# A change to a kernel

A Trainium2 kernel in raw Bass. Each change is traced through the code before it is run; then its result is given, and at the end why.

## The inputs

From the reference program:

~~~python
kernel_name = 'mk_cond_seq_d4_seqx_r8_79cba3'
~~~

The reference program's inputs, by name, type and shape:

~~~text
x: float32 [32, 128, 144]
cond_1152: float32 [32, 144]
L0_cond_P: float32 [144, 64]
L0_cond_W: float32 [2016, 144]
L0_cond_b: float32 [2016]
L1_cond_qkv_w: float32 [144, 432]
L1_cond_qkv_b: float32 [432]
L1_cond_proj_w: float32 [144, 144]
L1_cond_proj_b: float32 [144]
L1_cond_fc1_w: float32 [144, 576]
L1_cond_fc1_b: float32 [576]
L1_cond_fc2_w: float32 [576, 144]
L1_cond_fc2_b: float32 [144]
L1_cond_ada_w: float32 [144, 864]
L1_cond_ada_b: float32 [864]
L2_cond_g1: float32 [1]
L2_cond_g2: float32 [1]
L2_cond_qkv_w: float32 [432, 144]
L2_cond_qkv_b: float32 [432]
L2_cond_qg: float32 [1]
L2_cond_kg: float32 [1]
L2_cond_proj_w: float32 [144, 144]
L2_cond_proj_b: float32 [144]
L2_cond_fc1_w: float32 [576, 144]
L2_cond_fc1_b: float32 [576]
L2_cond_fc2_w: float32 [144, 576]
L2_cond_fc2_b: float32 [144]
L2_cond_ada_w: float32 [864, 144]
L2_cond_ada_b: float32 [864]
L3_cond_w_adaln: float32 [144, 864]
L3_cond_b_adaln: float32 [864]
L3_cond_w_qkv: float32 [144, 432]
L3_cond_b_qkv: float32 [432]
L3_cond_w_proj: float32 [144, 144]
L3_cond_b_proj: float32 [144]
L3_cond_w_gate: float32 [144, 4]
L3_cond_w1: float32 [4, 144, 576]
L3_cond_b1: float32 [4, 576]
L3_cond_w2: float32 [4, 576, 144]
L3_cond_b2: float32 [4, 144]
~~~

## The kernel

This version passes the check below. Parts that the changes do not touch are left out, as marked.

~~~python
from contextlib import ExitStack
import numpy as np
import concourse.bass as bass
from concourse import mybir
F32 = mybir.dt.float32
BF16 = mybir.dt.bfloat16
F32R = mybir.dt.float32r
ACT = mybir.ActivationFunctionType
ALU = mybir.AluOpType
AX = mybir.AxisListType
P = 128
B = 32
T = 128
D = 144
DT = D - P
# ... lines 16 to 20 left out
R = 64
# ... lines 22 to 38 left out
def program(nc, t):
    ctx = ExitStack()
    with ctx:
# ... lines 42 to 45 left out
        bank = [ctx.enter_context(nc.psum_tensor(f"bank{i}", [P, 512], F32)) for i in range(8)]
        x_all = sb("x_all", [P, B, D])
        ident = sb("ident", [P, P])
        identb = sb("identb", [P, P], BF16)
        w_main = [sb(f"w_main{l}", [P, MAIN_W[l]]) for l in range(L)]
        w_tail = [sb(f"w_tail{l}", [DT + 1, TAIL_W[l]]) for l in range(L)]
# ... lines 52 to 78 left out
        with adapter:
            def asb(name, shape, dt=F32):
                return adapter.enter_context(nc.sbuf_tensor(name, shape, dt))
            qt = asb("qt", [P, D])
            u0 = asb("u0", [P, R])
            u1 = asb("u1", [DT, R])
# ... lines 85 to 88 left out
            with ExitStack() as c:
# ... lines 90 to 97 left out
                sc1 = tsb("sc1", [DT + 1, B])
                ada0 = tsb("ada0", [P, L, 6 * D])
                ada1 = tsb("ada1", [DT + 1, L, 6 * D])
                adat0 = tsb("adat0", [P, L, 4, P])
                adat1 = tsb("adat1", [DT + 1, L, 4, P])
                sk0 = tsb("sk0", [P, R * R])
                sk1 = tsb("sk1", [DT + 1, R * R])
# ... lines 105 to 123 left out
                with nc.Block() as block:
                    @block.sync
                    def _(sp):
                        sp.dma_start(ident[:, :], t["ident"]).then_inc(consts_in, 16)
                        sp.dma_start(cond[:, :], t["cond"]).then_inc(cond_in, 16)
                        sp.dma_start(sign[:, :], t["sign"]).then_inc(consts_in, 16)
                        sp.dma_start(qt[0:R, :], t["pt"]).then_inc(consts_in, 16)
# ... lines 131 to 136 left out
                        sp.dma_start(x_all[:, :, :], t["x"].rearrange("b t d -> t b d")).then_inc(consts_in, 16)
# ... lines 138 to 148 left out
                    def _(act):
# ... lines 150 to 153 left out
                        for l in range(L):
                            act.dma_start(w_main[l][:, :], t[f"main{l}"]).then_inc(w_in[l], 16)
                            act.dma_start(w_tail[l][:, :], t[f"tail{l}"]).then_inc(w_in[l], 16)
                            act.dma_start(w_last[l][:, :], t[f"last{l}"]).then_inc(w_in[l], 16)
# ... lines 158 to 161 left out
                        for n in range(0, 8, 2):
                            act.wait_ge(raw_mm, n + 1)
                            nc.scalar.copy(araw[:, n * 512:(n + 1) * 512], bank[4 + n % 4][0:B, :]).then_inc(raw_ev_act, 1)
                    @block.vector
                    def _(dve):
# ... lines 167 to 171 left out
                        nc.vector.tensor_copy(identb[:, :], ident[:, :]).then_inc(ones_ready, 1)
                        dve.wait_ge(th_done, 1)
                        nc.vector.scalar_tensor_tensor(out=sil[:, :], in0=th[:, :], scalar=1.0, in1=cond[:, :], op0=ALU.add, op1=ALU.mult).then_inc(sil_done, 1)
# ... lines 175 to 177 left out
                        nc.vector.tensor_scalar(sc1[0:DT, :], bank[0][0:DT, B:2 * B], 0.5, None, ALU.mult).then_inc(sc_done, 1)
                        for which in range(4):
                            dve.wait_ge(ada_done, 1)
                            one = float(which % 2)
                            nc.vector.tensor_scalar(mod[:, :, which, :], bank[0][:, 0:L * 4 * B].rearrange("p (l w b) -> p l w b", l=L, w=4)[:, :, which, :], one, None, ALU.add).then_inc(mod_ev, 1)
                            nc.vector.tensor_scalar(modt[:, :, which, :], bank[1][:, 0:L * 4 * B].rearrange("p (l w b) -> p l w b", l=L, w=4)[:, :, which, :], one, None, ALU.add).then_inc(mod_ev, 1)
# ... lines 184 to 191 left out
                    def _(pe):
                        pe.wait_ge(sil_done, 1)
                        nc.tensor.transpose(bank[0][:, 0:B], sil[:, 0:P], ident[0:B, 0:B])
                        nc.tensor.transpose(bank[0][0:DT, B:2 * B], sil[:, P:D], ident[0:B, 0:B]).then_inc(sct_done, 1)
                        pe.wait_ge(sc_done, 2)
                        pe.wait_ge(ada_in, 64)
                        for l in range(L):
                            for w, col in enumerate((0, 1, 3, 4)):
# ... lines 200 to 203 left out
                                last = nc.tensor.matmul(bank[1][:, o:o + B], adat1[:, l, w, :], sc1[:, :], start=False, stop=True)
                        last.then_inc(ada_done, 1)
                        for g in range(L * 2):
# ... lines 207 to 209 left out
                            last = nc.tensor.matmul(bank[2 + g // 3][0:B, o:o + D], sc1[:, :], ada1[:, g // 2, col * D:(col + 1) * D], start=False, stop=True)
                            if g % 3 == 2:
                                last.then_inc(gate_mm, 3)
# ... lines 213 to 219 left out
            with ExitStack() as c:
# ... lines 221 to 252 left out
                for k in range(TERMS - 1, 0, -1):
                    for h in range(2):
                        units.append(((ident, ex), ey, y, z, 1 / k, h, len(units) - 1))
# ... lines 256 to 276 left out
                with nc.Block() as block:
# ... lines 278 to 298 left out
                    def _(act):
                        nc.scalar.mul(ey[:, :, :], ex[:, :, :], -1.0).then_inc(first_ev, 1)
                        nc.scalar.mul(ez[:, :, :], ex[:, :, :], 1 / TERMS).then_inc(first_ev, 1)
                        nc.scalar.mul(twice[:, :], ident[:, :], 2.0).then_inc(first_ev, 1)
# ... lines 303 to 312 left out
                        for l in range(L):
                            act.wait_ge(w_in[l], W_LOADED)
                            nc.scalar.copy(w_hi[l][:, :], w_raw[l][:, 0, :]).then_inc(hi_done, 1)
                            nc.scalar.copy(w_st[l][:, :], w_raw[l][:, 1, :]).then_inc(hi_done, 1)
                        act.wait_ge(unit_ev, len(units))
                    @block.tensor
                    def _(pe):
                        def part(u, q):
# ... lines 321 to 329 left out
                            for half in range(2):
                                rows = slice(half * R, (half + 1) * R)
                                mm = nc.tensor.matmul(dst[rows, q * R:(q + 1) * R], lhs[rows, h * HALF + q, :], ident[rows, rows] if rhs is None else rhs[rows, h * HALF + q, :],
                                                      start=added is None, stop=added is None or q == HALF - 1)
                            if q == HALF - 1:
                                mm.then_inc(unit_mm, 1)
                        for k in range(R):
                            for u, q in parts[k]:
                                part(u, q)
                            pe.wait_ge(reduced, k + 1)
                            nc.tensor.matmul(bank[k % 2][0:R, k:D], ident[0:R, k:k + 1].to_broadcast([R, R]), qa[:, k:D], start=True, stop=True).then_inc(row_done, 1)
                        for u, q in parts[R]:
                            part(u, q)
                        pe.wait_ge(back, 2 * R + 3)
                        nc.tensor.transpose(bank[0][:, 0:R], qt[0:R, 0:P], ident[0:R, 0:R])
                        nc.tensor.transpose(bank[0][0:DT, R:2 * R], qt[0:R, P:D], ident[0:R, 0:R]).then_inc(ut_mm, 1)
                    @block.vector
                    def _(dve):
                        nc.vector.tensor_copy(qa[:, :], qt[0:R, :]).then_inc(reduced, 1)
                        for k in range(R):
                            done = k * STEPS
                            v = vs[:, k, k:D]
                            dve.wait_ge(row_done, k + 1)
                            nc.vector.tensor_copy(v, bank[k % 2][0:R, k:D]).then_inc(chain, 1)
                            dve.wait_ge(chain, done + 1)
                            nc.vector.tensor_tensor(prod[:, k:D], v, qa[:, k:D], ALU.mult).then_inc(chain, 1)
                            nc.vector.tensor_scalar(half_sign, vs[:, k, k:k + 1], 0.0, 0.5, ALU.is_ge, ALU.subtract).then_inc(chain, 1)
                            dve.wait_ge(chain, done + 3)
                            nc.vector.tensor_reduce(dot, prod[:, k:D], AX.X, ALU.add).then_inc(chain, 1)
                            dve.wait_ge(chain, done + 4)
                            dve.wait_ge(nrm_done, k + 1)
                            nc.vector.scalar_tensor_tensor(out=signed, in0=nrm, scalar=2.0, in1=half_sign, op0=ALU.mult, op1=ALU.mult).then_inc(chain, 1)
                            dve.wait_ge(chain, done + 5)
                            nc.vector.tensor_tensor(vs[:, k, k:k + 1], vs[:, k, k:k + 1], signed, ALU.add).then_inc(chain, 1)
                            nc.vector.scalar_tensor_tensor(out=w, in0=qa[:, k:k + 1], scalar=signed, in1=dot, op0=ALU.mult, op1=ALU.add)
                            dve.wait_ge(chain, done + 6)
                            nc.vector.tensor_tensor(tt, vs[:, k, k:k + 1], signed, ALU.mult).then_inc(chain, 1)
                            dve.wait_ge(chain, done + 7)
                            nc.vector.reciprocal(inv_t[:, k:k + 1], tt).then_inc(chain, 1)
                            dve.wait_ge(chain, done + 8)
                            nc.vector.scalar_tensor_tensor(out=coef, in0=w, scalar=-1.0, in1=inv_t[:, k:k + 1], op0=ALU.mult, op1=ALU.mult).then_inc(back, 1)
                            dve.wait_ge(back, k + 1)
                            nc.vector.scalar_tensor_tensor(out=qa[:, k:D], in0=v, scalar=coef, in1=qa[:, k:D], op0=ALU.mult, op1=ALU.add).then_inc(reduced, 1)
                            dve.wait_ge(reduced, k + 2)
                        nc.vector.memset(qt[:, :], 0.0).then_inc(back, 1)
                        dve.wait_ge(back, R + 1)
                        nc.vector.tensor_copy(qt[0:R, 0:R], ident[0:R, 0:R]).then_inc(back, 1)
                        for i in range(R):
                            k = R - 1 - i
                            dve.wait_ge(back, R + 2 + i)
                            nc.vector.tensor_tensor(prod[:, k:D], vs[:, k, k:D], qt[0:R, k:D], ALU.mult).then_inc(chain, 1)
                            dve.wait_ge(chain, i * 3 + (R * STEPS + 1))
                            nc.vector.tensor_reduce(dot, prod[:, k:D], AX.X, ALU.add).then_inc(chain, 1)
                            dve.wait_ge(chain, i * 3 + (R * STEPS + 2))
                            nc.vector.scalar_tensor_tensor(out=coef, in0=dot, scalar=-1.0, in1=inv_t[:, k:k + 1], op0=ALU.mult, op1=ALU.mult).then_inc(chain, 1)
                            dve.wait_ge(chain, i * 3 + (R * STEPS + 3))
                            nc.vector.scalar_tensor_tensor(out=qt[0:R, k:D], in0=vs[:, k, k:D], scalar=coef, in1=qt[0:R, k:D], op0=ALU.mult, op1=ALU.add).then_inc(back, 1)
                        dve.wait_ge(back, 2 * R + 2)
                        nc.vector.tensor_copy(qt[R:P, :], qt[0:R, :]).then_inc(back, 1)
                        dve.wait_ge(ut_mm, 1)
                        nc.vector.tensor_copy(u0[:, :], bank[0][:, 0:R]).then_inc(ut_mm, 1)
                        nc.vector.tensor_copy(u1[:, :], bank[0][0:DT, R:2 * R]).then_inc(ut_mm, 1)
                        dve.wait_ge(ut_mm, 3)
            with ExitStack() as c:
                def tsb(name, shape, dt=F32):
                    return c.enter_context(nc.sbuf_tensor(name, shape, dt))
                def tsem(name):
                    return c.enter_context(nc.semaphore(name))
                xc = tsb("xc", [P, 2, 2, D])
                yc = tsb("yc", [P, 2, R])
                xt0 = tsb("xt0", [P, 2, 2 * T])
                xt1 = tsb("xt1", [DT, 2, 2 * T])
                zt = tsb("zt", [P, 2, T])
                bm = tsb("bm", [P, 2, D])
                staged = tsem("staged")
                xt_mm = tsem("xt_mm")
                xt_done = tsem("xt_done")
                z_mm = tsem("z_mm")
                z_done = tsem("z_done")
                rot_mm = tsem("rot_mm")
                x_done = tsem("x_done")
# ... lines 411 to 416 stand in the diff
                        def stage(q, u):
                            nc.gpsimd.tensor_copy(xc[:, u, :, :], x_all[:, bass.ds(q * 2, 2), :]).then_inc(staged, 1)
                            nc.gpsimd.tensor_copy(yc[:, u, :], ew[:, q, :]).then_inc(staged, 1)
                        stage(0, 0)
                        stage(1, 1)
                        with nc.gpsimd.Fori(1, PAIRS // 2) as i:
                            for u in range(2):
                                pool.wait_ge(ones_ready, 1)
                                pool.wait_ge(x_done, i * 2 - 1 + u)
                                stage(i * 2 + u, u)
                    @block.tensor
                    def _(pe):
                        with nc.tensor.Fori(0, PAIRS // 2) as i:
                            for u in range(2):
# ... lines 431 to 454 stand in the diff
                        with nc.scalar.Fori(0, PAIRS // 2) as i:
# ... lines 456 to 475 stand in the diff
                                nc.vector.bn_stats(stats[:, 0, :], x_all[:, n * 2, :])
                                nc.vector.bn_stats(stats[:, 1, :], x_all[:, n * 2 + 1, :]).then_inc(st_done, 1)
                                dve.wait_ge(ones_ready, 1)
                                dve.wait_ge(st_done, n + 1)
                                nc.vector.bn_aggr(aggr[:, 0, :], stats[:, 0, :])
                                nc.vector.bn_aggr(aggr[:, 1, :], stats[:, 1, :]).then_inc(var_done, 1)
                                dve.wait_ge(var_done, n + 1)
                                nc.vector.tensor_copy(mean_all[:, bass.ds(n * 2, 2)], aggr[:, :, 0])
                                nc.vector.tensor_scalar(var_all[:, bass.ds(n * 2, 2)], aggr[:, :, 1], 1e-6, None, ALU.add).then_inc(rs_done, 1)
                        dve.wait_ge(rs_done, PAIRS)
        gate_all = sb("gate_all", [P, 2, B, D])
        with nc.Block() as block:
            @block.sync
            def _(sp):
                load_gates(sp, 0)
                load_gates(sp, 1)
            @block.gpsimd
            def _(pool):
                nc.gpsimd.tensor_tensor(rstd_all[:, :], var_all[:, :], mhalf[:, :].to_broadcast([P, B]), ALU.pow).then_inc(ones_ready, 1)
                pool.wait_ge(ones_ready, 6)
        def variance(dve, rms, both, b, done, ms, count):
            if rms:
                nc.vector.scalar_tensor_tensor(out=both[:, 1:2], in0=both[:, 0:1], scalar=both[:, 0:1], in1=both[:, 1:2], op0=ALU.mult, op1=ALU.add).then_inc(ms, 1)
                dve.wait_ge(ms, count + 1)
                nc.vector.tensor_scalar(var_all[:, bass.ds(b, 1)], both[:, 1:2], 1e-24 / D, None, ALU.max).then_inc(done, 1)
            else:
                nc.vector.tensor_copy(mean_all[:, bass.ds(b, 1)], both[:, 0:1])
                nc.vector.tensor_scalar(var_all[:, bass.ds(b, 1)], both[:, 1:2], 1e-6, None, ALU.add).then_inc(done, 1)
        with ExitStack() as c:
            def tsb(name, shape, dt=F32):
                return c.enter_context(nc.sbuf_tensor(name, shape, dt))
            turned = nc.dram_tensor("turned", [B, H, T, DH], F32, kind="Internal").ap()
            hn = tsb("h_hn", [P, 2, D])
            ht0 = tsb("h_ht0", [P, 2, T])
            ht1 = tsb("h_ht1", [DT + 1, 2, T])
            qkv = tsb("h_qkv", [P, 2, 3 * D])
            qk_prod = tsb("h_qk_prod", [P, H, H, DH])
            score = tsb("h_score", [P, 2, H, H])
            top = tsb("h_top", [P, H])
            prob = tsb("h_prob", [P, 2, H, H])
            rsum = tsb("h_rsum", [P, 2, H])
            pv_prod = tsb("h_pv_prod", [P, 2, H, H, DH])
            out_h = tsb("h_out", [P, 2, D])
            y = tsb("h_y", [P, 2, D])
            at0 = tsb("h_at0", [P, 2, T])
            at1 = tsb("h_at1", [DT + 1, 2, T])
            upd = tsb("h_upd", [P, 2, D])
            names = ("set hn_done ht_mm ht_done qkv_mm qkv_done qk_done score_done max_done sub_done exp_done sum_done rsum_done pv_done "
                     "pvsum_mm out_done turn_out turn_in y_mm y_done proj_mm upd_done x_new stat_done aggr_done var_new rstd_new").split()
            S = {k: sem("h_" + k) for k in names}
            b_tp, b_mm, b_sum, b_ty, b_pj = bank[0:5]
            def drive(eng, step):
                step(-1, 1, middle=False, sums=False, last=False)
                step(0, 0, sums=False, last=False)
                step(1, 1, last=False)
                step(2, 0)
                step(3, 1)
                with eng.Fori(0, (B - 6) // 2) as i:
                    step(i * 2 + 4, 0)
                    step(i * 2 + 5, 1)
                step(B - 2, 0)
                step(B - 1, 1, front=False)
                step(B, 0, front=False, middle=False)
                step(B + 1, 1, front=False, middle=False, sums=False)
            with nc.Block() as block:
                @block.tensor
                def _(pe):
                    def step(b, u, front=True, middle=True, sums=True, last=True):
                        w = 1 - u
                        if front:
                            pe.wait_ge(S["hn_done"], b + 2)
                            nc.tensor.transpose(b_tp[:, 0:T], hn[:, w, 0:P], ident[:, :])
                            nc.tensor.transpose(b_tp[0:DT, T:2 * T], hn[:, w, P:D], ident[:, :]).then_inc(S["ht_mm"], 1)
                        if sums:
                            pe.wait_ge(S["pv_done"], b)
                            if last:
                                pe.wait_ge(S["out_done"], b - 1)
                            for k in range(H):
                                mm = nc.tensor.matmul(b_sum[:, 0:D], ident[:, :], pv_prod[:, w, k, :, :].rearrange("p h d -> p (h d)"), start=(k == 0), stop=(k == H - 1))
                            mm.then_inc(S["pvsum_mm"], 1)
                        if last:
                            pe.wait_ge(S["turn_in"], (b - 1) * 16)
                            nc.tensor.transpose(b_ty[:, 0:T], y[:, u, 0:P], ident[:, :])
                            nc.tensor.transpose(b_ty[0:DT, T:2 * T], y[:, u, P:D], ident[:, :]).then_inc(S["y_mm"], 1)
                        if last:
# ... lines 561 to 575 left out
                def _(act):
                    def step(b, u, front=True, middle=True, sums=True, last=True):
                        w = 1 - u
                        if last:
                            act.wait_ge(S["y_mm"], b - 1)
                            nc.scalar.copy(at0[:, u, :], b_ty[:, 0:T]).then_inc(S["y_done"], 1)
                            nc.scalar.copy(at1[0:DT, u, :], b_ty[0:DT, T:2 * T]).then_inc(S["y_done"], 1)
# ... lines 583 to 585 left out
                        if front:
# ... lines 587 to 589 left out
                            nc.scalar.copy(qkv[:, w, :], b_mm[:, 0:3 * D]).then_inc(S["qkv_done"], 1)
                    drive(nc.scalar, step)
                @block.gpsimd
                def _(pool):
                    def step(b, u, front=True, middle=True, sums=True, last=True):
                        w = 1 - u
                        if middle:
                            pool.wait_ge(S["exp_done"], b + 1)
                            if sums and last:
# ... lines 599 to 601 left out
                        if last:
# ... lines 603 to 607 left out
                def _(sp):
                    def step(b, u, front=True, middle=True, sums=True, last=True):
# ... lines 610 to 618 left out
                def _(dve):
                    def step(b, u, front=True, middle=True, sums=True, last=True):
                        w = 1 - u
                        nb = b + 1
                        if front:
                            nc.vector.tensor_scalar(hn[:, w, :], x_all[:, nb, :], mean_all[:, bass.ds(nb, 1)], rstd_all[:, bass.ds(nb, 1)], ALU.subtract, ALU.mult).then_inc(S["hn_done"], 1)
# ... lines 625 to 629 left out
                        if front:
                            dve.wait_ge(S["ht_mm"], b + 2)
                            nc.vector.tensor_scalar(ht0[:, w, :], b_tp[:, 0:T], mod[:, 0, 1, bass.ds(nb, 1)], mod[:, 0, 0, bass.ds(nb, 1)], ALU.mult, ALU.add).then_inc(S["ht_done"], 1)
                            nc.vector.tensor_scalar(ht1[0:DT, w, :], b_tp[0:DT, T:2 * T], modt[0:DT, 0, 1, bass.ds(nb, 1)], modt[0:DT, 0, 0, bass.ds(nb, 1)], ALU.mult, ALU.add).then_inc(S["ht_done"], 1)
                        if middle:
                            dve.wait_ge(S["qk_done"], b + 1)
                            nc.vector.tensor_reduce(score[:, u, :, :], qk_prod[:, :, :, :], AX.X, ALU.add).then_inc(S["score_done"], 1)
                        if sums:
                            dve.wait_ge(S["rsum_done"], b)
                            dve.wait_ge(S["pvsum_mm"], b)
                            if last:
# ... lines 641 to 648 left out
                        if last:
# ... lines 650 to 653 left out
                            nc.vector.tensor_tensor(x_all[:, pb, :], x_all[:, pb, :], upd[:, u, :], ALU.add).then_inc(S["x_new"], 1)
                            dve.wait_ge(ones_ready, 1)
                            dve.wait_ge(S["x_new"], b - 1)
                            nc.vector.bn_stats(stats[:, u, :], x_all[:, pb, :]).then_inc(S["stat_done"], 1)
# ... lines 658 to 662 left out
                        if middle:
                            dve.wait_ge(S["exp_done"], b + 1)
                            nc.vector.tensor_reduce(rsum[:, u, :], prob[:, u, :, :], AX.X, ALU.add).then_inc(S["sum_done"], 1)
# ... lines 666 to 676 left out
        S = {k: sem("a_" + k) for k in names}
# ... lines 678 to 682 left out
        def attention(l):
            with ExitStack() as c:
# ... lines 685 to 708 left out
                at1 = tsb(f"a{l}_at1", [DT + 1, T])
# ... lines 710 to 744 left out
                with nc.Block() as block:
# ... lines 746 to 749 left out
                    def _(pe):
                        def step(b, u, A=True, B_=True, C=True, D_=True, F=True, N=True):
# ... lines 752 to 764 left out
                            if F:
# ... lines 766 to 770 left out
                                nc.tensor.transpose(b_mm[:, 0:T], at[:, u, 0:P], ident[:, :])
                                nc.tensor.transpose(b_mm[0:DT, T:2 * T], at[:, u, P:D], ident[:, :]).then_inc(S["at_mm"], 1)
                            if A:
# ... lines 774 to 776 left out
                                nc.tensor.transpose(b_t[:, 0:T], hn[:, u, 0:P], ident[:, :])
                                nc.tensor.transpose(b_t[:, T:2 * T], hn_st[:, u, :, :].rearrange("p c f -> p (c f)"), ident[:, :]).then_inc(S["ht_mm"], 1)
# ... lines 779 to 807 left out
                            if D_:
                                pe.wait_ge(S["ot_done"], n)
                                for g in range(4):
                                    mm = nc.tensor.transpose(b_ov[:, g * T:(g + 1) * T], ot[:, g, :], ident[:, :])
# ... lines 812 to 842 left out
                    def _(act):
                        def step(b, u, A=True, B_=True, C=True, D_=True, F=True, N=True):
                            n = b + base
                            w = 1 - u
                            if F:
                                act.wait_ge(S["at_mm"], n - 1)
                                nc.scalar.copy(at0[:, :], b_mm[:, 0:T]).then_inc(S["at_ev"], 1)
                                nc.scalar.copy(at1[0:DT, :], b_mm[0:DT, T:2 * T]).then_inc(S["at_ev"], 1)
                            if A:
                                act.wait_ge(S["ht_done"], 2 * n + 6)
                                nc.scalar.copy(hi[:, :, :], ht[:, :, :]).then_inc(S["hi_done"], 1)
                            if B_:
# ... lines 855 to 860 left out
                                for s in range(2):
                                    dst = stack[:, (w, 2)[s], :, 0:PIECES * DH].rearrange("p h (c d) -> p h c d", d=DH)
                                    dst = dst[:, :, 1::2, :] if s == 0 else dst[:, :, 0:3, :]
                                    nc.scalar.copy(dst, src[:, s].unsqueeze(2).to_broadcast([P, H, 3, DH])).then_inc(S["high_done"], 1)
                            if C:
# ... lines 866 to 868 left out
                                nc.scalar.copy(va[:, u, :, 0:DH], qkvs[:, u, 2 * D:3 * D].rearrange("p (h d) -> p h d", d=DH)).then_inc(S["va_done"], 1)
                            if D_:
                                act.wait_ge(S["pv_mm"], n)
                                nc.scalar.copy(ot[:, :, :].rearrange("p g t -> p (g t)"), b_ov[:, :]).then_inc(S["ot_done"], 1)
                            if B_:
                                act.wait_ge(S["rest_done"], n + 2)
                                less = rest[:, :].rearrange("p (s h d) -> p s h d", s=2, d=DH)
                                for s in range(2):
                                    dst = stack[:, (w, 2)[s], :, 0:PIECES * DH].rearrange("p h (c d) -> p h c d", d=DH)
                                    dst = dst[:, :, 2::2, :] if s == 0 else dst[:, :, 3:5, :]
                                    nc.scalar.copy(dst, less[:, s].unsqueeze(2).to_broadcast([P, H, 2, DH])).then_inc(S["midp_done"], 1)
                            if A:
# ... lines 881 to 883 left out
                                nc.scalar.copy(qkvs[:, u, :], b_mm[:, 0:3 * D]).then_inc(S["qkv_done"], 1)
# ... lines 885 to 891 left out
                            if B_:
                                act.wait_ge(S["ks_mm"], n + 2)
                                nc.scalar.copy(ks[:, w, :, :], tk16).then_inc(S["ks_done"], 1)
# ... lines 895 to 927 left out
                    def _(dve):
                        def step(b, u, A=True, B_=True, C=True, D_=True, F=True, N=True):
# ... lines 930 to 938 left out
                            if A:
# ... lines 940 to 942 left out
                                nc.vector.tensor_scalar(ht[:, 0, :], b_t[:, 0:T], mod[:, l, 1, bass.ds(b + 2, 1)], mod[:, l, 0, bass.ds(b + 2, 1)], ALU.mult, ALU.add).then_inc(S["ht_done"], 1)
                                nc.vector.tensor_scalar(ht[:, 1, :], b_t[:, T:2 * T], modt[:, l, 1, bass.ds(b + 2, 1)], modt[:, l, 0, bass.ds(b + 2, 1)], ALU.mult, ALU.add).then_inc(S["ht_done"], 1)
# ... lines 945 to 962 left out
                            if A and rms:
                                dve.wait_ge(S["square_done"], n + 3)
                                nc.vector.tensor_reduce(ssum[:, :], sq[:, :].rearrange("p (g d) -> p g d", d=DH), AX.X, ALU.add).then_inc(S["ssum_done"], 1)
# ... lines 966 to 979 left out
                            if N:
                                if not (isinstance(b, int) and b < -1):
                                    dve.wait_ge(S["ht_mm"], n + 2)
                                for dst, src in ((hn[:, w, :], x_all[:, b + 3, 0:P]),
                                                 (hn_st[:, w, :, 0:DT], x_all[:, b + 3, P:D].unsqueeze(1).to_broadcast([P, 4, DT]))):
# ... lines 985 to 988 left out
                            if F:
# ... lines 990 to 992 left out
                                nc.vector.tensor_tensor(x_all[:, b - 2, :], x_all[:, b - 2, :], upd[:, u, :], ALU.add).then_inc(S["x_new"], 1)
                                dve.wait_ge(ones_ready, 1)
                                dve.wait_ge(S["x_new"], n - 1)
                                nc.vector.bn_stats(stats[:, u, :], x_all[:, b - 2, :]).then_inc(S["stat_done"], 1)
# ... lines 997 to 1006 left out
        def mlp(l):
# ... lines 1008 to 1015 left out
            with ExitStack() as c:
# ... lines 1017 to 1054 left out
                with nc.Block() as block:
                    @block.tensor
                    def _(pe):
                        def step(g, u, second=True, front=True, products=True, stats_of_last=True):
# ... lines 1059 to 1084 left out
                            def transposes():
# ... lines 1086 to 1088 left out
                                for s in range(G):
                                    nc.tensor.transpose(b_h0[:, s * T:(s + 1) * T], hn[:, s, 0:P], ident[:, :])
                                for s in range(G):
                                    if s == 0 and l == 2 and front:
                                        pe.wait_ge(S["lg_done"], n + 2)
                                    mm = nc.tensor.transpose(b_h1[:, s * T:(s + 1) * T], hn_st[:, s, :, :].rearrange("p c f -> p (c f)"), ident[:, :])
                                mm.then_inc(S["h_mm"], 1)
                            def logits():
                                pe.wait_ge(S["set"], 2)
                                pe.wait_ge(S["h_done"], n * 2 * G + 4 * G)
                                for s in range(G):
                                    nc.tensor.matmul(b_lg[:, s * E:(s + 1) * E], h[:, 0, s * T:(s + 1) * T], w_main[2][:, off_gate:off2], start=True, stop=False)
                                    mm = nc.tensor.matmul(b_lg[:, s * E:(s + 1) * E], h[0:DT + 1, 1, s * T:(s + 1) * T], w_tail[2][:, off_gate:off2], start=False, stop=True)
# ... lines 1102 to 1122 left out
                    def _(act):
                        def step(g, u, second=True, front=True, products=True, stats_of_last=True):
                            n = g + base
                            w = 1 - u
                            def high_parts():
                                act.wait_ge(S["h_done"], n * 2 * G + 4 * G)
                                nc.scalar.copy(hi[:, w, :, :], h[:, :, :]).then_inc(S["hi_done"], 1)
# ... lines 1130 to 1172 left out
                    def _(sp):
                        if l < 2:
                            load_gates(sp, phase + 1)
                        else:
                            def step(g, u, second=True, front=True, products=True, stats_of_last=True):
                                n = g + base
                                if products:
                                    sp.wait_ge(S["x_new"], n + 1)
                                    sp.dma_start(t["out"][bass.ds(g * G, G)].rearrange("b t d -> t b d"), x_all[:, bass.ds(g * G, G), :]).then_inc(S["stored"], 16)
# ... lines 1182 to 1184 left out
                    def _(dve):
                        def step(g, u, second=True, front=True, products=True, stats_of_last=True):
                            n = g + base
                            w = 1 - u
                            def take(e):
                                for half in range(2):
# ... lines 1191 to 1195 left out
                                    for s in range(2 * half, 2 * half + 2):
# ... lines 1197 to 1203 left out
                                        else:
                                            if s == 2 * half:
                                                dve.wait_ge(S["upd_done"], (n * experts + e) * 2 + half - 1)
                                            mm = nc.vector.scalar_tensor_tensor(out=upd[:, s, :], in0=src, scalar=wts[:, u, s, e:e + 1], in1=upd[:, s, :], op0=ALU.mult, op1=ALU.add)
                                    mm.then_inc(S["upd_done"], 1)
                            if front:
# ... lines 1210 to 1214 left out
                                for s in range(G):
                                    q = g * G + G + s
                                    nc.vector.tensor_scalar(h[:, 0, s * T:(s + 1) * T], b_h0[:, s * T:(s + 1) * T], mod[:, l, 3, bass.ds(q, 1)], mod[:, l, 2, bass.ds(q, 1)], ALU.mult, ALU.add).then_inc(S["h_done"], 1)
                                for s in range(G):
                                    q = g * G + G + s
                                    nc.vector.tensor_scalar(h[:, 1, s * T:(s + 1) * T], b_h1[:, s * T:(s + 1) * T], modt[:, l, 3, bass.ds(q, 1)], modt[:, l, 2, bass.ds(q, 1)], ALU.mult, ALU.add).then_inc(S["h_done"], 1)
                            if second:
                                for s in range(G):
                                    q = g * G + 2 * G + s
                                    for dst, src in ((hn[:, s, :], x_all[:, q, 0:P]),
                                                     (hn_st[:, s, :, 0:DT], x_all[:, q, P:D].unsqueeze(1).to_broadcast([P, 4, DT]))):
# ... lines 1226 to 1229 left out
                            if front and l == 2:
# ... lines 1231 to 1243 left out
                                nc.vector.tensor_tensor(cmp[:, :, :, :], cmp[:, :, :, :], cmp2[:, :, :, :], ALU.add).then_inc(S["sel_done"], 1)
                                dve.wait_ge(S["sel_done"], step_of + 5)
                                nc.vector.tensor_reduce(sel[:, :, :], cmp[:, :, :, :], AX.X, ALU.add).then_inc(S["sel_done"], 1)
# ... lines 1247 to 1250 left out
                                nc.vector.tensor_reduce(tops[:, :], wts[:, w, :, :], AX.X, ALU.add).then_inc(S["sel_done"], 1)
# ... lines 1252 to 1255 left out
                            if stats_of_last and l < 2:
                                dve.wait_ge(ones_ready, 1)
                                dve.wait_ge(S["x_new"], n)
                                for s in range(G):
                                    mm = nc.vector.bn_stats(st[:, s, :], x_all[:, (g - 1) * G + s, :])
# ... lines 1261 to 1272 left out
                            if products:
                                take(experts - 1)
                                xs = x_all[:, bass.ds(g * G, G), :]
# ... lines 1276 to 1279 left out
                                nc.vector.tensor_tensor(xs, xs, upd[:, :, :], ALU.add).then_inc(S["x_new"], 1)
# ... lines 1281 to 1300 left out
def lay_out(x):
# ... lines 1302 to 1322 left out
    a["ident"] = np.eye(P, dtype=np.float32)
# ... lines 1324 to 1326 left out
    for l in range(L):
        for w, col in enumerate((0, 1, 3, 4)):
            last = np.zeros((D + 1, DT + 1), np.float32)
            last[:, :DT] = ada[l][:, col * D + P:(col + 1) * D]
            last[D, DT] = 1 - w % 2
            a["adat"][l, w] = four_times(last, 1)
# ... lines 1333 to 1341 left out
    )):
# ... lines 1343 to 1348 left out
        a[f"last{l}"] = np.concatenate([m for _, m in f2], 1)
# ... lines 1350 to 1360 left out
~~~

## The check

Each version is built for the chip and then run in the instruction-level simulator with its race detector on. The run must end, and the outputs must be finite and agree with the reference within bounds. A version can fail by a data race, a semaphore race, a deadlock, NaN or inf, wrong values, a read of memory that it has not written, or a refusal by the build. The simulator fills memory that was never written with NaN and refuses most reads of bytes that still belong to an earlier tile.

## Change 1, to the kernel above

~~~diff
--- before.py
+++ after.py
@@ -411,6 +411,10 @@
                 st_done = tsem("st_done")
                 var_done = tsem("var_done")
                 rs_done = tsem("rs_done")
+                xt_at = [bank[3 * u][:, :].rearrange("p (k c) -> p k c", k=2) for u in range(2)]
+                z_at = [bank[3 * u + 1][:, 0:T] for u in range(2)]
+                bm_at = [bank[3 * u + 1][:, T:T + D] for u in range(2)]
+                rot_at = [bank[3 * u + 2][:, 0:2 * D].rearrange("p (s d) -> p s d", s=2) for u in range(2)]
                 with nc.Block() as block:
                     @block.gpsimd
                     def _(pool):
@@ -431,24 +435,29 @@
                                 n = i * 2 + u
                                 pe.wait_ge(staged, n * 2 + 2)
                                 for s in range(2):
-                                    nc.tensor.transpose(bank[0][:, s * T:(s + 1) * T], xc[:, u, s, 0:P], ident[:, :])
+                                    nc.tensor.transpose(xt_at[u][:, 0, s * T:(s + 1) * T], xc[:, u, s, 0:P], ident[:, :])
                                 for s in range(2):
-                                    last = nc.tensor.transpose(bank[1][0:DT, s * T:(s + 1) * T], xc[:, u, s, P:D], ident[:, :])
+                                    last = nc.tensor.transpose(xt_at[u][0:DT, 1, s * T:(s + 1) * T], xc[:, u, s, P:D], ident[:, :])
                                 last.then_inc(xt_mm, 1)
                                 for s in range(2):
                                     h = slice(s * R, (s + 1) * R)
-                                    nc.tensor.matmul(bank[3][h, 0:D], yc[h, u, :], qt[h, :], start=True, stop=True)
+                                    nc.tensor.matmul(bm_at[u][h, :], yc[h, u, :], qt[h, :], start=True, stop=True)
+                            for u in range(2):
+                                n = i * 2 + u
                                 pe.wait_ge(ones_ready, 1)
                                 pe.wait_ge(xt_done, n + 1)
                                 for s in range(2):
                                     h = slice(s * R, (s + 1) * R)
-                                    nc.tensor.matmul(bank[2][h, 0:T], u0[:, :], xt0[:, u, s * T:(s + 1) * T], start=True, stop=False)
-                                    last = nc.tensor.matmul(bank[2][h, 0:T], u1[:, :], xt1[:, u, s * T:(s + 1) * T], start=False, stop=True)
+                                    z = z_at[u][h, :]
+                                    nc.tensor.matmul(z, u0[:, :], xt0[:, u, s * T:(s + 1) * T], start=True, stop=False)
+                                    last = nc.tensor.matmul(z, u1[:, :], xt1[:, u, s * T:(s + 1) * T], start=False, stop=True)
                                 last.then_inc(z_mm, 1)
+                            for u in range(2):
+                                n = i * 2 + u
                                 pe.wait_ge(z_done, n + 1)
                                 for s in range(2):
                                     h = slice(s * R, (s + 1) * R)
-                                    last = nc.tensor.matmul(bank[4 + s][:, 0:D], zt[h, u, :], bm[h, u, :], start=True, stop=True)
+                                    last = nc.tensor.matmul(rot_at[u][:, s, :], zt[h, u, :], bm[h, u, :], start=True, stop=True)
                                 last.then_inc(rot_mm, 1)
                     @block.scalar
                     def _(act):
@@ -456,20 +465,22 @@
                             for u in range(2):
                                 n = i * 2 + u
                                 act.wait_ge(z_mm, n + 1)
-                                nc.scalar.copy(zt[:, u, :], bank[2][:, 0:T])
-                                nc.scalar.copy(bm[:, u, :], bank[3][:, 0:D]).then_inc(z_done, 1)
+                                nc.scalar.copy(zt[:, u, :], z_at[u])
+                                nc.scalar.copy(bm[:, u, :], bm_at[u]).then_inc(z_done, 1)
                     @block.vector
                     def _(dve):
                         with nc.vector.Fori(0, PAIRS // 2) as i:
                             for u in range(2):
                                 n = i * 2 + u
                                 dve.wait_ge(xt_mm, n + 1)
-                                nc.vector.tensor_copy(xt0[:, u, :], bank[0][:, 0:2 * T])
-                                nc.vector.tensor_copy(xt1[:, u, :], bank[1][0:DT, 0:2 * T]).then_inc(xt_done, 1)
+                                nc.vector.tensor_copy(xt0[:, u, :], xt_at[u][:, 0, :])
+                                nc.vector.tensor_copy(xt1[:, u, :], xt_at[u][0:DT, 1, :]).then_inc(xt_done, 1)
+                            for u in range(2):
+                                n = i * 2 + u
                                 dve.wait_ge(rot_mm, n + 1)
                                 for s in range(2):
                                     seq = n * 2 + s
-                                    last = nc.vector.tensor_tensor(x_all[:, seq, :], xc[:, u, s, :], bank[4 + s][:, 0:D], ALU.add)
+                                    last = nc.vector.tensor_tensor(x_all[:, seq, :], xc[:, u, s, :], rot_at[u][:, s, :], ALU.add)
                                 last.then_inc(x_done, 1)
                                 dve.wait_ge(ones_ready, 1)
                                 dve.wait_ge(x_done, n + 1)
~~~

### Trace

1. The diff, hunk by hunk.
 - Hunk 1 adds views per u: `xt_at` (bank 3u, as [P, 2, 256]), `z_at` (bank 3u+1, columns 0:128), `bm_at` (bank 3u+1, columns 128:272), `rot_at` (bank 3u+2, columns 0:288 as [P, 2, 144]).
 - Hunk 2 splits the PE body into three loops over u: transposes and bm, then z, then rot. Besides ones_ready, the semaphores are staged, xt_mm, xt_done, z_mm, z_done and rot_mm.
 - Hunk 3 makes ACT copy from `z_at[u]` and `bm_at[u]`, and splits the DVE body into an xt loop and a rot loop. `rot_at[u][:, s, :]` replaces `bank[4 + s]`.

2. Shapes. Bank 3u holds 2 × 256 = 512 fp32, exactly 2 KiB. z and bm end at column 272, rot at 288. `xt0[:, u, :]` is [128, 256] and matches `xt_at[u][:, 0, :]`; `xt1[:, u, :]` is [16, 256] and matches `xt_at[u][0:DT, 1, :]`. Each matmul output stays in one bank. The add reads `xc` from SBUF and one input from PSUM, as VectorE allows. The shapes hold.

3. Do z and bm damage each other in one bank? bm is issued first with `start=True`, on rows 0:64 and 64:128. Later z uses `start=True` on the same bank and quadrants, which clears the bits there. The Trainium skill's PSUM page says that only bits are cleared and data is kept. No later matmul accumulates onto bm before ACT reads it. Within z, the pair for s=0 finishes on quadrants 0 and 1 before s=1 opens quadrants 2 and 3, so no partial sum loses its bits. The two halves of xt are transposes, each written once with no accumulation. These sums stand.

4. First trip, i=0. Pool has issued `stage(0, 0)` and `stage(1, 1)`, so staged reaches 4. PE waits for 2, fills bank 0 and the bm part of bank 1, then waits for 4 and fills banks 3 and 4. xt_mm becomes 1, then 2. DVE copies xt for u=0 and u=1, so xt_done becomes 1, 2. PE runs z for u=0 and u=1 (z_mm 1, 2); ACT answers with z_done 1, 2; PE runs rot (rot_mm 1, 2); DVE adds (x_done 1, 2). Nobody waits for a later phase of its own, so no cycle appears.

5. Next trip, i=1. Pool waits for x_done >= 1 before `stage(2, 0)`, which takes staged to 6, and for x_done >= 2 before `stage(3, 1)`, which takes it to 8. PE waits for 6 and 8. The last trip has the same offsets: with i = 7 and PAIRS = 16, n = 14 and 15, staged 30 and 32, x_done 13 and 14. The counts meet, and each semaphore has one incrementing engine.

6. Can PE overwrite a bank still being read? Bank 3u is rewritten on the next trip after PE passed `pe.wait_ge(xt_done, n + 1)`. Bank 3u+1 is rewritten after PE passed z_done for that u; the increment sits on ACT's second copy, and the queue is FIFO. Bank 3u+2 is rewritten after staged for n+2, which Pool raises only after x_done for n. All three are closed by those waits.

7. Do engines meet in one bank within a trip? DVE reads bank 0 while PE writes bm into bank 1 or transposes into bank 3. ACT reads bank 1 while PE writes z into bank 4. DVE reads bank 2 while PE writes rot into bank 5. The bank numbers differ, and each read follows the last write of its bank through xt_mm, z_mm or rot_mm.

8. SBUF reuse. DVE rewrites `xt0[:, u, :]` after the next xt_mm, which PE raises behind the old z reads, and after DVE itself passed the old rot_mm. ACT rewrites `zt` and `bm` after the next z_mm, behind rot on PE, whose matmuls complete in program order. `xc[:, u]` is restaged only after x_done. No reuse is open.

9. Now PE against PE. The rot loop is `nc.tensor.matmul(rot_at[u][:, s, :], zt[h, u, :], bm[h, u, :], start=True, stop=True)` with h = 0:64 for s=0 and 64:128 for s=1. The contraction is 64 rows, so the two matmuls sit in different row tiles, at rows 0 and 64. Each writes all 128 partitions. Before the change they went to `bank[4]` and `bank[5]`. After it both go to bank 3u+2, at columns 0:144 and 144:288.

10. Does anything order these two? They are adjacent on PE, with no wait between them. Completion in program order does not keep their writes apart: the skill's TensorE page says that matmuls on different row groups run concurrently, their starts about 4 ns apart. The PSUM page states that different row tiles may not access the same bank at once, that software must synchronise them, and that two such writes into one bank × quadrant raise `PSUM_COLLISION` from 4 columns up. Here there are 144 columns and all four quadrants are shared. Disjoint columns do not help. This conflict stays open, on every trip and for both u.

11. Does the same fault lie in bm or z? bm also uses two row tiles, but s=0 writes partitions 0:64 and s=1 64:128, so the quadrants differ, which the measurements show clean. z uses K=128 and K=16, both starting at row 0, so they are not two row positions of one tiling mode. Only rot is affected.

12. Forecast. Counts, slots, written bits and cross-engine reuse all hold. The one fault is the row-tile pair of rot sharing bank 2 or bank 5 with nothing between them, met in the first trip. In the arithmetic the values would still be right, so failure depends on the checker treating this as a bank conflict. That keeps some chance of a pass, but the likeliest first failure is an unordered PSUM bank conflict.

Verdict before the run: it fails with a data race (chance of passing: 36 in 100).

### Result

The version failed with a data race.

~~~text
PsumBankConflict: PSUM bank conflict (core 0): PE WRITE(bank2) and the earlier PE WRITE(bank2) both use PSUM bank 2, partitions 0-31, and nothing orders them: the earlier instruction is PE instruction #1081 and engine PE is only synchronized with PE instructions through #1076. PSUM collision: two Tensor Engine matmuls from different row tiles (stationary operands at SBUF partitions 0 and 64, tiling mode 64x128) write the same PSUM bank quadrant (partitions 0-127 and 0-127) without ordering. The PE array runs different row tiles of one tiling mode concurrently; on trn2 this is NRT error 1004 (PSUM_COLLISION) at 4 or more fp32 columns per matmul and silently wrong sums at 1-2 columns.
Prior Instruction I-3994 :  PE Matmult wait:S[z_done]>=R[PE_tmp_3966] out=[dt.float32@bank2_set:[[512, 128], [1, 144]]] in=[dt.float32@bm_set:[[288, 64], [1, 144]], dt.float32@zt_set:[[256, 64], [1, 128]]] start_tensor_calc=True stop_tensor_calc=True tile_size=(64, 128) tile_position=(0, 0) 
Current Instruction I-3995 :  PE Matmult out=[dt.float32@bank2_set+144:[[512, 128], [1, 144]]] in=[dt.float32@bm_set+18432:[[288, 64], [1, 144]], dt.float32@zt_set+16384:[[256, 64], [1, 128]]] start_tensor_calc=True stop_tensor_calc=True tile_size=(64, 128) tile_position=(64, 0)  update:S[rot_mm]++1
~~~

## Trying a fix

Step 10 found this fault: I-3994 and I-3995 are the `rot_at[0]` pair, tile positions (0, 0) and (64, 0), sharing bank 2 at columns 0 and 144. Each s needs its own bank; 6 and 7 are unused by this block's printed lines.

~~~diff
--- before.py
+++ after.py
@@ -415,5 +415,5 @@
                 z_at = [bank[3 * u + 1][:, 0:T] for u in range(2)]
                 bm_at = [bank[3 * u + 1][:, T:T + D] for u in range(2)]
-                rot_at = [bank[3 * u + 2][:, 0:2 * D].rearrange("p (s d) -> p s d", s=2) for u in range(2)]
+                rot_at = [[bank[k][:, 0:D] for k in (3 * u + 2, 6 + u)] for u in range(2)]
                 with nc.Block() as block:
                     @block.gpsimd
@@ -458,5 +458,5 @@
                                 for s in range(2):
                                     h = slice(s * R, (s + 1) * R)
-                                    last = nc.tensor.matmul(rot_at[u][:, s, :], zt[h, u, :], bm[h, u, :], start=True, stop=True)
+                                    last = nc.tensor.matmul(rot_at[u][s], zt[h, u, :], bm[h, u, :], start=True, stop=True)
                                 last.then_inc(rot_mm, 1)
                     @block.scalar
@@ -481,5 +481,5 @@
                                 for s in range(2):
                                     seq = n * 2 + s
-                                    last = nc.vector.tensor_tensor(x_all[:, seq, :], xc[:, u, s, :], rot_at[u][:, s, :], ALU.add)
+                                    last = nc.vector.tensor_tensor(x_all[:, seq, :], xc[:, u, s, :], rot_at[u][s], ALU.add)
                                 last.then_inc(x_done, 1)
                                 dve.wait_ge(ones_ready, 1)
~~~

The pairs now write banks 2 and 6, then 5 and 7, so no two row tiles share a bank. All eight banks are used, and no count changes. The staged wait still follows both DVE reads before a bank is rewritten. What remains is a fault the first one hid, in the u=1 half or on a later trip, or a leftover use of bank 6 or 7 in the unprinted lines. Both look unlikely. Chance of passing: 88 in 100.

The patched version passed the check.

The run confirms that giving each `s` its own bank removes the rot conflict and that nothing hidden behind it fails the check; the patched version was not run on a chip. The patch cures the fault and keeps the three split loops, at the price of banks 6 and 7. "no two row tiles share a bank" is false beyond rot: the two `bm_at[u]` halves, from rows 0 and 64, still share bank 3u+1, in different quadrants.

## Why change 1 failed

The deciding rule is in the Trainium skill's PSUM page: TensorE writes from different row tiles may not use one PSUM bank at the same time, and software must order them. Before the change, `bank[4 + s][:, 0:D]` protected the pair by giving each row tile its own bank.

A chip would be harmed: the page measures error 1004 at four or more fp32 columns, and here there are 144 per matmul.

The trace in hindsight. The forecast of a data race was right, and steps 9 and 10 decided it.

Step 11 is false where it says of bm that "the quadrants differ, which the measurements show clean". The PSUM page's clean runs on different quadrants paired two different engines, not two TensorE row tiles, and its quoted tiling guide bars different row tiles from one bank without that exception. The patched version keeps both bm halves in one bank, so the simulator accepts them.

The result settles step 12's doubt: the checker does treat the rot pair as a bank conflict.

To carry over. When outputs that had separate PSUM banks are packed into one, check the SBUF start partitions of each matmul's operands: two unordered matmuls from different row tiles of one tiling mode can collide in a shared bank and quadrant even at disjoint columns.
